# A change to a kernel

A Trainium2 kernel in raw Bass. Each change is traced through the code before it is run; then its result is given, and at the end why.

## The reference

~~~python
import numpy as np
import jax
import jax.numpy as jnp
def _softmax(x, axis=-1):
    return jax.nn.softmax(x, axis=axis)
def _gelu(x):
    return jax.nn.gelu(x, approximate=True)
def _silu(x):
    return jax.nn.silu(x)
def _sigmoid(x):
    return jax.nn.sigmoid(x)
def _layernorm(x, axis=-1, eps=1e-05):
    m = jnp.mean(x, axis=axis, keepdims=True)
    v = jnp.var(x, axis=axis, keepdims=True)
    return (x - m) / jnp.sqrt(v + eps)
def _scatter_add(tgt, idx, src, axis=0):
    return tgt.at[idx].add(src)
def _segment_sum(src, seg, n):
    return jax.ops.segment_sum(src, seg, n)
kernel_name = 'mk_gnn_ffn_d1_gnn_r32_4f9da9'
def setup_inputs(seed: int=0):
    np.random.seed(seed)
    _w = jnp.asarray
    def _rec_inputs():
        import jax
        import jax.numpy as jnp
        _gk = jax.random.key(seed)
        x = -0.0003713 + 1 * jax.random.normal(jax.random.fold_in(_gk, 1), (3125, 256), jnp.float32)
        _s = jax.random.randint(jax.random.fold_in(_gk, 2), (25000,), 0, 3125, jnp.int32)
        _d = jax.random.randint(jax.random.fold_in(_gk, 3), (25000,), 0, 3125, jnp.int32)
        _loop = jnp.arange(3125, dtype=jnp.int32)
        src = jnp.concatenate([_s, _d, _loop])
        dst = jnp.concatenate([_d, _s, _loop])
        _o = jnp.argsort(dst, stable=True)
        src = src[_o]
        dst = dst[_o]
        return (x, src, dst)
    x, src, dst = _rec_inputs()
    def _L0_gnn_setup():
        import jax, jax.numpy as jnp
        import numpy as np
        N_NODES = 50000
        N_EDGES = 25000
        D_IN = 256
        D_OUT = 256
        key = jax.random.key(seed)
        k_feat, k_src, k_dst, k_ws, k_wn, k_b = jax.random.split(key, 6)
        feat = jax.random.normal(k_feat, (N_NODES, D_IN), dtype=jnp.float32)
        src = jax.random.randint(k_src, (N_EDGES,), 0, N_NODES)
        dst = jax.random.randint(k_dst, (N_EDGES,), 0, N_NODES)
        scale = 1.0 / np.sqrt(D_IN)
        W_self = jax.random.normal(k_ws, (D_IN, D_OUT), dtype=jnp.float32) * scale
        W_neigh = jax.random.normal(k_wn, (D_IN, D_OUT), dtype=jnp.float32) * scale
        b = jnp.zeros((D_OUT,), dtype=jnp.float32)
        return {'feat': feat, 'W_self': W_self, 'W_neigh': W_neigh, 'b': b, 'src': src, 'dst': dst}
    _L0_gnn_all = _L0_gnn_setup()
    _L0_gnn_in = {k: v for k, v in _L0_gnn_all.items() if k in ('W_self', 'W_neigh', 'b')}
    del _L0_gnn_all
    def _L0_ffn_setup():
        import jax, jax.numpy as jnp
        import numpy as np
        B, S, H, F, E, K = (8, 128, 256, 512, 16, 2)
        EPS = 1e-05
        key = jax.random.key(seed)
        ks = jax.random.split(key, 9)
        sc = 0.02
        return {'x': jax.random.normal(ks[0], (B, S, H), dtype=jnp.float32), 'gate_w': jax.random.normal(ks[1], (H, E), dtype=jnp.float32) * sc, 'gate_b': jnp.zeros((E,), dtype=jnp.float32), 'w1': jax.random.normal(ks[2], (E, H, F), dtype=jnp.float32) * sc, 'b1': jnp.zeros((E, F), dtype=jnp.float32), 'w2': jax.random.normal(ks[3], (E, F, H), dtype=jnp.float32) * sc, 'b2': jnp.zeros((E, H), dtype=jnp.float32), 'gamma': jnp.ones((H,), dtype=jnp.float32), 'beta': jnp.zeros((H,), dtype=jnp.float32)}
    _L0_ffn_all = _L0_ffn_setup()
    _L0_ffn_in = {k: v for k, v in _L0_ffn_all.items() if k in ('gate_w', 'gate_b', 'w1', 'b1', 'w2', 'b2', 'gamma', 'beta')}
    del _L0_ffn_all
    return {'x': x, 'src': src, 'dst': dst, 'L0_gnn_W_self': _L0_gnn_in['W_self'], 'L0_gnn_W_neigh': _L0_gnn_in['W_neigh'], 'L0_gnn_b': _L0_gnn_in['b'], 'L0_ffn_gate_w': _L0_ffn_in['gate_w'], 'L0_ffn_gate_b': _L0_ffn_in['gate_b'], 'L0_ffn_w1': _L0_ffn_in['w1'], 'L0_ffn_b1': _L0_ffn_in['b1'], 'L0_ffn_w2': _L0_ffn_in['w2'], 'L0_ffn_b2': _L0_ffn_in['b2'], 'L0_ffn_gamma': _L0_ffn_in['gamma'], 'L0_ffn_beta': _L0_ffn_in['beta']}
def reference(x, src, dst, L0_gnn_W_self, L0_gnn_W_neigh, L0_gnn_b, L0_ffn_gate_w, L0_ffn_gate_b, L0_ffn_w1, L0_ffn_b1, L0_ffn_w2, L0_ffn_b2, L0_ffn_gamma, L0_ffn_beta):
    import jax
    import jax.numpy as jnp
    def _L0_gnn_ref(feat, W_self, W_neigh, b, src, dst):
        import jax, jax.numpy as jnp
        import numpy as np
        N_NODES = 50000
        N_EDGES = 25000
        D_IN = 256
        D_OUT = 256
        n = feat.shape[0]
        msg = feat[src]
        agg = jax.ops.segment_sum(msg, dst, num_segments=n)
        deg = jax.ops.segment_sum(jnp.ones_like(dst, dtype=feat.dtype), dst, num_segments=n)
        h_neigh = agg / jnp.maximum(deg, 1.0)[:, None]
        out = feat @ W_self + h_neigh @ W_neigh + b
        return out
    def _L0_ffn_ref(x, gate_w, gate_b, w1, b1, w2, b2, gamma, beta):
        import jax, jax.numpy as jnp
        import numpy as np
        B, S, H, F, E, K = (8, 128, 256, 512, 16, 2)
        EPS = 1e-05
        gate_logits = x @ gate_w + gate_b
        topk_vals, topk_idx = jax.lax.top_k(gate_logits, K)
        topk_w = jax.nn.softmax(topk_vals, axis=-1)
        h = jax.nn.relu(jnp.einsum('bsh,ehf->bsef', x, w1) + b1)
        expert_out = jnp.einsum('bsef,efh->bseh', h, w2) + b2
        sel = jnp.take_along_axis(expert_out, topk_idx[:, :, :, None], axis=2)
        moe = jnp.sum(topk_w[..., None] * sel, axis=2)
        y = x + moe
        mu = jnp.mean(y, axis=-1, keepdims=True)
        var = jnp.var(y, axis=-1, keepdims=True)
        return (y - mu) / jnp.sqrt(var + EPS) * gamma + beta
    x = x + _L0_gnn_ref(_layernorm(x, axis=-1), L0_gnn_W_self, L0_gnn_W_neigh, L0_gnn_b, src, dst)
    x = x + _L0_ffn_ref(_layernorm(x, axis=-1)[None], L0_ffn_gate_w, L0_ffn_gate_b, L0_ffn_w1, L0_ffn_b1, L0_ffn_w2, L0_ffn_b2, L0_ffn_gamma, L0_ffn_beta)[0]
    return x
_drawn_inputs = setup_inputs
def setup_inputs(seed=0):
    import zlib
    import numpy as np
    out = dict(_drawn_inputs(seed))
    spreads = {'L0_gnn_b': (0.0, 0.1),
     'L0_ffn_gate_b': (0.0, 0.286),
     'L0_ffn_b1': (0.0, 0.8),
     'L0_ffn_b2': (0.0, 0.269),
     'L0_ffn_gamma': (1.0, 0.2),
     'L0_ffn_beta': (0.0, 0.1)}
    factors = {}
    for name, (base, spread) in spreads.items():
        noise = np.random.default_rng([zlib.crc32(name.encode()), seed]).standard_normal(out[name].shape)
        drawn = base * np.exp(spread * noise) if base else spread * noise
        out[name] = jnp.asarray(drawn.astype(out[name].dtype))
    for name, factor in factors.items():
        out[name] = (out[name] * factor).astype(out[name].dtype)
    return out
~~~

## The kernel

This version passes the check below. Parts that the changes do not touch are left out, as marked.

~~~python
import concourse.bass as bass
from concourse import mybir
from contextlib import ExitStack
N = 3125
D = 256
E = 53125
NEXP = 16
F = 512
EPS = 1e-5
P = 128
KC = D // P
FC = F // P
BT = 125
NB = N // BT
# ... lines 15 to 20 left out
QT = 4
PAIR = 2
# ... lines 23 to 34 left out
AGGW = N + P
# ... lines 36 to 38 left out
NITEM = NEXP + (2 * N - NEXP) // P
# ... lines 40 to 46 left out
PRO_AT = [sum(PRO[:c]) for c in range(len(PRO) + 1)]
NPRO = len(PRO)
# ... lines 49 to 53 left out
TAIL_AT = [sum(TAIL[:q]) for q in range(len(TAIL) + 1)]
NT = len(TAIL)
# ... lines 56 to 63 stand in the diff
    ACT = mybir.ActivationFunctionType
    AX = mybir.AxisListType
    ctx = ExitStack()
    with ctx:
        def sb(name, shape, dt=f32):
            return ctx.enter_context(nc.sbuf_tensor(name, shape, dt))
        def sem(name):
            return ctx.enter_context(nc.semaphore(name))
# ... lines 72 to 81 left out
        posf = sb("posf", [BT, NB, 2])
        oh2 = sb("oh2", [BT, NB, 2 * NEXP], f16)[:, :, :]
        places = sb("places", [BT, NB, 2], i32)[:, :, :]
        ident = sb("ident", [P, P])
        ident16 = sb("ident16", [P, P], f16)
        iotap = sb("iotap", [P, 1])
        mhalf = sb("mhalf", [P, 8])
        quads = sb("quads", [P, 3])
        quads_eps = sb("quads_eps", [P, 3])
        iota16 = sb("iota16", [P, P], f16)
        ones16 = sb("ones16", [P, P], f16)
        lower16 = sb("lower16", [BT, BT], f16)
        gw = sb("gw", [P, KC, NEXP])
# ... lines 95 to 104 stand in the diff
        epsr = sb("epsr", [BT, NB])
        items = sb("items", [1, NITEM + 4], i32)
        tok_of = sb("tok_of", [P, NITEM + 4], i32)
        meta_of = sb("meta_of", [P, NITEM + 4], i32)
        rstds = sb("rstds", [BT, NB])
        irregular = sb("irregular", [1, 1], i32)
        arena = sb("arena", [P, ARENA])
        at = [0]
        def part(words):
            a = at[0]
            at[0] += words
            assert at[0] <= ARENA, at[0]
            return arena[:, a:a + words]
# ... lines 118 to 121 left out
        X = w2_f[0:BT, 0:NB * D].rearrange("p (b d) -> p b d", d=D)
# ... lines 123 to 176 left out
        own = agg_f[0:BT, AGGW:AGGW + NB * D].rearrange("p (b d) -> p b d", d=D)
        row_tok = agg_f[0:BT, AGGW:AGGW + NB * D].bitcast(f16).rearrange("p (b v k c) -> p b v k c", v=2, k=2, c=P)[:, :, 0, :, :]
        row_blk = agg_f[0:BT, AGGW:AGGW + NB * D].bitcast(f16).rearrange("p (b v k c) -> p b v k c", v=2, k=2, c=P)[:, :, 1, :, :]
# ... lines 180 to 183 left out
        xtT = part(KC * BT).rearrange("p (k t) -> p k t", t=BT)
        stats = part(6)[0:BT, :]
        mv = part(4)[0:BT, :].rearrange("p (v s) -> p v s", s=2)
        nmr = part(2)[0:BT, :]
        sc = [part(1)[0:BT, :] for _ in range(2)]
# ... lines 189 to 213 stand in the diff
            w = W1 if c < 2 else W2
            return w[:, e, :, :, :].rearrange("p a k f -> p a (k f)")[:, :, (c % 2) * PIECE:(c % 2 + 1) * PIECE]
# ... lines 216 to 222 left out
        def weight_piece(n):
            e, c = divmod(n, 4)
            t, scale = (w1, WS1) if c < 2 else (w2, WS2)
# ... lines 226 to 229 left out
            place = piece_place(n)
            hi, lo = [place[:, a, :].rearrange("p (c d) -> p c d", c=2) for a in range(2)]
            return hi, lo, scale, there, stage_of(n)
        BK = NB * 2
        EQ = [0, 3, 6, 10, 13]
# ... lines 235 to 240 left out
        tile_of = part(BK)[0:BT, :].bitcast(i32)
# ... lines 242 to 295 left out
        PS = ctx.enter_context(nc.psum_tensor("PS", [P, 8, 512], f32))
# ... lines 297 to 300 left out
        p_deg = [PS[0:BT, 4 + v, D:D + 1] for v in range(2)]
        p_hT = [PS[:, v, 0:KC * P].rearrange("p (k t) -> p k t", t=P)[:, :, 0:BT] for v in range(2)]
        p_hw = [PS[0:BT, 2 + v, :] for v in range(4)]
        p_edges = [PS[:, 6 + h, 0:NSEG * P // 2].bitcast(f16) for h in range(2)]
        p_away = PS[0:1, 6, NSEG * P // 2:NSEG * P // 2 + 1]
        p_b1 = PS[:, 7, NSEG * P // 2:NSEG * P // 2 + NEXP * FC]
        p_fb = PS[:, 0, 0:D]
        p_fb_deg = PS[:, 1, 0:1]
        p_xT = PS[:, 6, 0:KC * P].rearrange("p (k t) -> p k t", t=P)
# ... lines 310 to 316 stand in the diff
        p_cnt = PS[:, 3, 0:NEXP]
        p_item = PS[0:1, 7, 2 * P:2 * P + NITEM]
        p_tok = PS[:, 1, 0:NITEM]
        p_blk = PS[:, 2, 0:NITEM]
        p_x16 = [PS[:, s, 0:256].bitcast(f16).rearrange("p (a k t) -> p a k t", a=2, k=KC) for s in range(2)]
        p_h = [PS[:, 2 + s, :] for s in range(2)]
        p_y = [PS[:, 4 + s, 0:D] for s in range(2)]
        p_sum = [PS[0:BT, (s + 4) % 8, :].rearrange("p (h d) -> p h d", d=D) for s in range(8)]
# ... lines 325 to 386 left out
        xx_stored = sem("xx_stored")
# ... lines 388 to 390 left out
        logits = sem("logits")
        logits_out = sem("logits_out")
# ... lines 393 to 404 left out
        gT_copied = sem("gT_copied")
        tail_loaded = sem("tail_loaded")
# ... lines 407 to 413 stand in the diff
        pos_made = sem("pos_made")
        rows_hot = sem("rows_hot")
        rows_scaled = sem("rows_scaled")
        counted = sem("counted")
# ... lines 418 to 449 left out
        DMA = 16
        def carry(engine):
            engine.sem_inc(waits_passed, 1)
        def counted_link(engine, signal, base):
            n = [0]
            def link(ins, alone=False):
                n[0] += 1
                ins.then_inc(signal, 1)
                engine.wait_ge(signal, base + n[0])
                if alone:
                    carry(engine)
            return link, n
        def rsqrt(v, link, var, tmp, y, eps=None):
# ... lines 463 to 485 left out
        def is_last(j):
            return isinstance(j, int) and j == NB - 1
        def is_late(j):
            return isinstance(j, int) and j >= NB - 2
        def x1_of(j):
# ... lines 491 to 498 stand in the diff
            if i < 1 or i > 21:
                return None
# ... lines 501 to 506 left out
        def _(sp):
            for c in range(NPRO):
                bs = slice(PRO_AT[c], PRO_AT[c + 1])
                for ps in HALVES:
                    sp.dma_start(X[ps, bs, :], x_b[ps, bs, :]).then_inc(x_loaded[c], DMA)
# ... lines 512 to 516 left out
            sp.sem_inc(xx_stored, DMA)
            sp.sem_inc(xh_stored, DMA)
            def xx_store(j):
                sp.wait_ge(x1_ready, j + 1)
                sp.wait_ge(xx_stored, DMA * (j + 1))
                sp.dma_start(out[j * BT:(j + 1) * BT, :], x1_of(j)).then_inc(xx_stored, DMA)
# ... lines 523 to 525 left out
            def weight_load(n):
                if n is None or n >= NPIECE:
                    return
                _, _, _, there, here = weight_piece(n)
# ... lines 530 to 557 left out
            def xb_load(q):
                bs = slice(TAIL_AT[q], TAIL_AT[q + 1])
                for ps in HALVES:
                    sp.dma_start(xb(bs.start, bs.stop)[ps], out_b[ps, bs, :]).then_inc(xb_loaded[q], DMA)
# ... lines 562 to 569 left out
            sp.dma_start(gamma_b, gamma.rearrange("(a d) -> a d", a=1).to_broadcast([BT, D])).then_inc(tail_loaded, DMA)
# ... lines 571 to 578 left out
            for q in range(NT):
                bs = slice(TAIL_AT[q], TAIL_AT[q + 1])
                for ps in HALVES:
                    sp.dma_start(Z[ps, bs, :, :], z_b[ps, bs, :, :]).then_inc(z_loaded[q], DMA)
            bs = slice(TAIL_AT[NT - 1], NB)
            sp.wait_ge(out_ready, 1)
            for ps in HALVES:
                sp.dma_start(out_b[ps, bs, :], Y[ps, bs, :]).then_inc(last_stored, DMA)
# ... lines 587 to 589 left out
        def _(pool):
# ... lines 591 to 614 left out
            def node_scales(c):
                bs = slice(PRO_AT[c], PRO_AT[c + 1])
                y, t0, t1 = rstd0[:, bs], tmp0[0][:, bs], tmp0[1][:, bs]
                link, _ = counted_link(pool, rsqrt_steps, 7 * c)
# ... lines 619 to 665 left out
            link, _ = counted_link(pool, rsqrt_steps, 7 * NPRO)
# ... lines 667 to 702 left out
            def row_scales(q):
                s, n = q % 2, TAIL[q]
                y, t0, t1 = rstd3[s][:, 0:n], tmp3[0][:, 0:n], tmp3[1][:, 0:n]
                link, _ = counted_link(pool, scale_steps, 5 * q)
# ... lines 707 to 715 left out
            def add_out(q):
                bs = slice(TAIL_AT[q], TAIL_AT[q + 1])
                pool.wait_ge(normed, q + 1)
                pool.wait_ge(xb_loaded[q], 2 * DMA)
                for ps in HALVES:
                    g.dma_start(out_b[ps, bs, :], Y[ps, bs, :], accum_op=ALU.add).then_inc(out_stored, DMA)
# ... lines 722 to 727 left out
        def _(act):
# ... lines 729 to 740 left out
            a.activation(wsn[:, 0, :, :], wsnf, ACT.Copy, scale=WSS).then_inc(wsn_hi, 1)
            def A_evict(j, s):
# ... lines 743 to 748 left out
                a.activation(AT[j % 2][:, :, QT * GD * s:QT * GD * s + n * GD].rearrange("p h (g l) -> p h g l", l=GD),
                             (p_A0[s % 2] if j == 0 else p_A[(BQ * j + s) % 4])[:, 0:n * BT].rearrange("p (g h l) -> p h g l", h=NB, l=GD), ACT.Copy).then_inc(A_out, 1)
            for k in range(NB + 3):
                b = k
                if b < NB:
                    if b in PRO_AT:
                        act.wait_ge(x_stats, PRO_AT.index(b) + 1)
                    a.activation(H[:, b, :], X[:, b, :], ACT.Identity, bias=nmr0[:, b:b + 1], scale=rstd0[:, b:b + 1]).then_inc(h_made, 1)
                b = k - 1
                if 0 <= b < NB:
# ... lines 759 to 761 left out
                    a.activation(hT[b % 4][:, 0, :, 0:BT], p_hT[b % 2], ACT.Copy).then_inc(hT_hi, 1)
                if b == TURN_WINDOWS_BEFORE + 1:
                    act.wait_ge(edges_turned, 1)
                    for h in range(2):
                        a.activation(edges[:, :, h, :], p_edges[h].rearrange("p (q u) -> p q u", u=QT), ACT.Copy).then_inc(edges_out, 1)
                    a.activation(b1T[:, :], p_b1, ACT.Copy).then_inc(b1_out, 1)
                b = k - 3
                if 0 <= b < NB:
                    act.wait_ge(hw_summed, b + 1)
                    a.activation(HW[0:BT, b, 0:D], p_hw[b % 4][:, D:2 * D], ACT.Copy).then_inc(hw_hi, 1)
# ... lines 772 to 775 left out
            def xt_make(j):
# ... lines 777 to 781 left out
                    act.wait_ge(xtT_made, j)
                    act.wait_ge(xt_lo, j - 1)
# ... lines 784 to 798 stand in the diff
            def xt_high(j):
                act.wait_ge(xt_made, j + 1)
                act.wait_ge(xh_stored, DMA * (j + 1))
                a.activation(xh[0:BT, 0, :], xt_of(j), ACT.Copy).then_inc(xt_hi, 1)
            def xtT_out(j):
                act.wait_ge(xtT_made, j + 2)
                to, of = (xtT2, p_xT2) if is_last(j) else (xtT, p_xT)
                a.activation(to, of[:, :, 0:BT], ACT.Copy).then_inc(xtT_copied, 1)
            def weight_high(n):
                if n is None:
                    return
                hi, _, scale, _, stage = weight_piece(n)
# ... lines 811 to 813 left out
                a.activation(hi, stage, ACT.Copy, scale=scale).then_inc(w_hi, 1)
            act.wait_ge(loop_open, 1)
            for i in range(NB):
# ... lines 817 to 827 left out
                A_evict(i + 1, 3)
                weight_high(slot_piece(i, 2))
# ... lines 830 to 848 stand in the diff
            act.wait_ge(delta, 1)
            a.activation(ratio[:, :], ratio[:, :], ACT.Exp).then_inc(ratio_made, 1)
            def x_out(s, m):
# ... lines 852 to 854 left out
                a.activation(xT[:, s % 2, :, :, :], p_x16[s % 2], ACT.Copy).then_inc(x16_copied, 1)
# ... lines 856 to 864 left out
            def high(s, m):
# ... lines 866 to 868 left out
                a.activation(hh[:, s % 2, :], hr[:, s % 2, :], ACT.Copy).then_inc(hi_split, 1)
            def weigh(s, m):
# ... lines 871 to 874 left out
                a.activation(yo[:, s, :], p_y[s % 2], ACT.Copy).then_inc(yo_ready, 1)
            act.wait_ge(items_ready, 1)
            act.sem_inc(relu_done, 2)
            act.sem_inc(yo_ready, 2)
            act.sem_inc(x16_copied, 4)
# ... lines 880 to 883 left out
            for n in range(-3, NITEM):
                act_step(n)
                if n == 9:
                    act.wait_ge(gates_made, 1)
                    for c in (0, 64):
                        a.activation(G3[:, :, c:c + GK], gates, ACT.Copy).then_inc(g3_hi, 1)
            for lo in range(0, NB, 8):
                hi = min(lo + 8, NB)
                act.wait_ge(gT_made, lo // 8 + 1)
                a.activation(gT[:, lo:hi, 0:BT], p_gT[:, lo:hi, 0:BT], ACT.Copy).then_inc(gT_copied, 1)
# ... lines 894 to 906 left out
        def _(pe):
# ... lines 908 to 938 left out
            def build_quad(j, s):
                m = BQ * j + s
                if j == 0:
                    to = p_A0[s % 2]
                    if s >= 2:
                        pe.wait_ge(A_out, s - 1)
                else:
                    to = p_A[m % 4]
# ... lines 947 to 973 left out
            pe.sem_inc(xtT_made, 1)
# ... lines 975 to 989 left out
            def aggregate(j, s):
# ... lines 991 to 995 left out
                    t.matmul(p_agg[j % 2], AT[j % 2][0:BT, h, :], HW[0:BT, h, D:HS - 1], start=(h == 0), stop=False)
                    ins = t.matmul(p_agg[j % 2][:, 0:D], AT[j % 2][0:BT, h, :], HW[0:BT, h, 0:D], start=False, stop=(h == NB - 1))
# ... lines 998 to 1017 stand in the diff
                for k in range(KC):
                    ins = t.transpose(to[:, k, 0:BT], xt_of(j)[:, k * P:(k + 1) * P], ident[0:BT, 0:BT])
                ins.then_inc(xtT_made, 1)
            def gate(j):
                pe.wait_ge(xtT_copied, j + 1)
                if is_last(j):
                    to, rows = p_lg2, xtT2
# ... lines 1025 to 1037 stand in the diff
            pe.wait_ge(cleared, 3)
            for i in range(NB):
                for s in range(BQ):
# ... lines 1041 to 1043 left out
                    if i == NB - 1:
                        if s == 1:
                            turn_xt(NB - 3)
                        if s == 3:
                            gate(NB - 3)
# ... lines 1049 to 1074 stand in the diff
                    ins = t.matmul(p_blk, row_blk[:, b, k, :], eq[:, j // QT, :, j % QT], start=(j == 0), stop=(j == BK - 1))
                ins.then_inc(chunk_done, 1)
# ... lines 1077 to 1108 left out
            pe.sem_inc(l1_done, 2)
            pe.sem_inc(l2_done, 2)
# ... lines 1111 to 1153 left out
        def _(dve):
# ... lines 1155 to 1205 left out
            def onehots(q):
                if q >= ORING:
                    dve.wait_ge(tiles_done, QT * (q - ORING + 1))
                rows = 2 * QT // PAIR
# ... lines 1210 to 1239 left out
            with dve.If(flag == 1):
# ... lines 1241 to 1244 left out
                dve.sem_inc(fb_added, 1)
# ... lines 1246 to 1279 left out
            dve.sem_inc(loop_open, 1)
# ... lines 1281 to 1285 left out
            def weight_low(n):
                if n is None:
                    return
                hi, lo, scale, _, stage = weight_piece(n)
                dve.wait_ge(w_hi, n + 1)
                v.scalar_tensor_tensor(lo, stage, scale, hi, ALU.mult, ALU.subtract).then_inc(w_lo, 1)
            def x1_norm(j):
# ... lines 1293 to 1296 left out
                v.scalar_tensor_tensor(x1, p_x1[j % 2], deg[:, 1:2], own[:, j, :], ALU.mult, ALU.add).then_inc(x1_made, 1)
# ... lines 1298 to 1305 left out
                    rsqrt_column(v, link, mv[:, j % 2, 1:2], scaled_var, tmp[0], rstds[:, j:j + 1])
                    v.scalar_tensor_tensor(nmr[:, j % 2:j % 2 + 1], mv[:, j % 2, 0:1], -1.0, rstds[:, j:j + 1], ALU.mult, ALU.mult).then_inc(late_scaled, 1)
# ... lines 1308 to 1393 stand in the diff
                    onehots(q)
# ... lines 1395 to 1436 stand in the diff
            link(v.tensor_reduce(itemf.rearrange("p (b k) -> p b k", k=2), at_e, AX.X, ALU.add))
            link(v.tensor_tensor(item16.rearrange("p q u -> p (q u)")[:, 0:BK], itemf, tile_of, ALU.add))
            for c in range(len(EQ) - 1):
                qs = slice(EQ[c], EQ[c + 1])
# ... lines 1441 to 1447 stand in the diff
                if c == 2:
                    dve.wait_ge(item_T, 1)
                    v.tensor_copy(items[:, 0:NITEM], p_item).then_inc(items_ready, 1)
            dve.wait_ge(items_ready, 1)
            first_expert = dve.value_load(items[0:1, 0:1], min_val=0, max_val=NEXP - 1)
            dve.wait_ge(chunk_done, len(EQ) - 1)
# ... lines 1454 to 1456 left out
            v.tensor_scalar(tok_of[:, 0:NITEM], tok_of[:, 0:NITEM], 1, None, ALU.logical_shift_right).then_inc(tok_of_made, 1)
            link(v.tensor_scalar(skip, slot_id, 0.5, float(SKIP), ALU.is_lt, ALU.mult))
            v.scalar_tensor_tensor(meta_of[:, 0:NITEM], slot_id, -2.0 * BT - 1.0, skip, ALU.add, ALU.add).then_inc(meta_of_made, 1)
            for c, (w, src_f, scale) in enumerate(((W1, wstg4, WS1), (W2, wstg3, WS2))):
                dve.wait_ge(last_hi, c + 1)
                whl = w[:, NEXP - 1, :, :, :].rearrange("p a k f -> p a (k f)")
                v.scalar_tensor_tensor(whl[:, 1, :], src_f, scale, whl[:, 0, :], ALU.mult, ALU.subtract).then_inc(last_lo, 1)
# ... lines 1464 to 1478 left out
            def gate_low():
                dve.wait_ge(g3_hi, 2)
                v.tensor_tensor(G3[:, :, 32:32 + GK], gates, G3[:, :, 0:GK], ALU.subtract).then_inc(g3_made, 1)
# ... lines 1482 to 1493 left out
            def split(s, m):
                n = 4 * m + s
                dve.wait_ge(hi_split, n + 1)
                v.tensor_tensor(hl[:, s % 2, :], hr[:, s % 2, :], hh[:, s % 2, :], ALU.subtract).then_inc(h_split, 1)
            dve.wait_ge(last_lo, 2)
            dve.wait_ge(w_lo, NPIECE)
            dve.sem_inc(h_split, 2)
# ... lines 1501 to 1512 left out
            v.tensor_tensor(b2s[64:96, :], b2f[64:96, :], b2s[64:96, :], ALU.subtract).then_inc(b2_made, 1)
# ... lines 1514 to 1566 left out
~~~

## The check

Each version is built for the chip and then run in the instruction-level simulator with its race detector on. The run must end, and the outputs must be finite and agree with the reference within bounds. A version can fail by a data race, a semaphore race, a deadlock, NaN or inf, wrong values, a read of memory that it has not written, or a refusal by the build. The simulator fills memory that was never written with NaN and refuses most reads of bytes that still belong to an earlier tile.

## Change 1, to the kernel above

~~~diff
--- before.py
+++ after.py
@@ -56,8 +56,15 @@
 PIECES = [(b, min(b + 2, TAIL_AT[q + 1])) for q in range(NT) for b in range(TAIL_AT[q], TAIL_AT[q + 1], 2)]
 GK = NEXP + 1
 PSPLIT = 112
-ROW_SETS = [(0, 5), (5, 10), (10, 15), (15, 20), (20, 23)]
-SET_AT = {hi: c for c, (_, hi) in enumerate(ROW_SETS)}
+SETS = 5
+SETB = NB // SETS
+LOGITS_IN = {7: 0, 12: 1, 17: 2, 22: 3}
+INDEX_IN = {8: 0, 13: 1, 18: 2, 22: 3}
+HOT_IN = {9: 0, 14: 1, 19: 2, 23: 3}
+PLACE_IN = {10: 0, 15: 1, 20: 2, 23: 3}
+ROWS_IN = {11: 0, 16: 1, 21: 2, 24: 3}
+TOKENS_IN = {12: 0, 17: 1, 22: 2}
+BLOCKS_IN = {13: 0, 18: 1, 23: 2}
 def build(nc, x, src, dst, w_self, w_neigh, gnn_b, gate_w, gate_b, w1, b1, w2, b2, gamma, beta, out):
     f32, f16, i32, u32 = mybir.dt.float32, mybir.dt.float16, mybir.dt.int32, mybir.dt.uint32
     ALU = mybir.AluOpType
@@ -95,10 +102,6 @@
         gb_b = sb("gb_b", [BT, NEXP])
         beta_b = sb("beta_b", [BT, D])
         b1T = sb("b1T", [P, NEXP * FC])
-        lg = sb("lg", [BT, NEXP])
-        m8 = sb("m8", [BT, 8])
-        i8 = sb("i8", [BT, 8], u32)
-        ohs = [sb(f"ohs{v}", [BT, NEXP], f16) for v in range(2)]
         cum = sb("cum", [BT, NEXP], f16)
         tok2 = sb("tok2", [BT, 2])
         ratio = sb("ratio", [BT, NB])
@@ -189,25 +192,21 @@
         deg = part(2)[0:BT, :]
         _, *tmp = [stats[:, c:c + 1] for c in range(3)]
         scaled_var = part(3)[0:BT, :]
-        picked = part(2 * NEXP)[0:BT, :].rearrange("p (k e) -> p k e", e=NEXP)
-        rowi = picked.rearrange("p k e -> p (k e)")[:, 0:10].bitcast(i32).rearrange("p (b k) -> p b k", k=2)
-        idx2, pos2, row2 = [part(2)[0:BT, :] for _ in range(3)]
-        rowi2 = part(2)[0:BT, :].bitcast(i32)
+        rowi = part(2 * SETB)[0:BT, :].bitcast(i32).rearrange("p (b k) -> p b k", k=2)
+        row16 = part(SETB)[0:BT, :].bitcast(f16).rearrange("p (b k) -> p b k", k=2)
         block1 = part(NB)[0:BT, :]
         last_x1 = agg_f[0:BT, NB * P // 2:NB * P // 2 + D]
         xtT2 = agg_f[:, NB * P // 2 + D:NB * P // 2 + D + KC * BT].rearrange("p (k t) -> p k t", t=BT)
         def set_parts(c):
-            lo, hi = ROW_SETS[c]
-            n = hi - lo
-            words = own[:, lo, :]
-            lgs = words[:, 0:n * NEXP].rearrange("p (b e) -> p b e", e=NEXP)
-            tops = words[:, 80:80 + n * 8].rearrange("p (b e) -> p b e", e=8)
-            idxs = words[:, 120:120 + n * 8].bitcast(u32).rearrange("p (b e) -> p b e", e=8)
-            ids = words[:, 160:160 + n * 2].rearrange("p (b k) -> p b k", k=2)
-            hots = words[:, 170:170 + n * NEXP // 2].bitcast(f16).rearrange("p (b e) -> p b e", e=NEXP)
+            words = own[:, SETB * c, :]
+            lgs = words[:, 0:SETB * NEXP].rearrange("p (b e) -> p b e", e=NEXP)
+            tops = words[:, 80:80 + SETB * 8].rearrange("p (b e) -> p b e", e=8)
+            idxs = words[:, 120:120 + SETB * 8].bitcast(u32).rearrange("p (b e) -> p b e", e=8)
+            ids = words[:, 160:160 + SETB * 2].rearrange("p (b k) -> p b k", k=2)
+            hots = words[:, 170:170 + SETB * NEXP // 2].bitcast(f16).rearrange("p (b e) -> p b e", e=NEXP)
             sums = words[:, 210:210 + NEXP]
-            picks = words[:, 0:n * 2 * NEXP].rearrange("p (b k e) -> p b k e", k=2, e=NEXP)
-            return lo, hi, n, lgs, tops, idxs, ids, hots, sums, picks
+            picks = words[:, 0:SETB * 2 * NEXP].rearrange("p (b k e) -> p b k e", k=2, e=NEXP)
+            return slice(SETB * c, SETB * (c + 1)), lgs, tops, idxs, ids, hots, sums, picks
         oh = [oh_extra] + [w1_f[:, LASTW + v * P * QT:LASTW + (v + 1) * P * QT].bitcast(f16).rearrange("p (r j u) -> p r j u", j=P, u=PAIR) for v in range(2)]
         def piece_place(n):
             e, c = divmod(n, 4)
@@ -310,7 +309,6 @@
         p_lgs = PS[0:BT, 7, 0:5 * NEXP].rearrange("p (b e) -> p b e", e=NEXP)
         p_lg1 = PS[0:BT, 3, 0:NEXP]
         p_lg2 = PS[0:BT, 2, 2 * P:2 * P + NEXP]
-        p_pos = PS[0:BT, 7, 2 * P:2 * P + NEXP]
         p_poss = PS[0:BT, 7, 2 * P:2 * P + 5 * NEXP].rearrange("p (b e) -> p b e", e=NEXP)
         p_xT2 = PS[:, 0, 0:KC * P].rearrange("p (k t) -> p k t", t=P)
         p_gT = PS[0:96, 0:4, :].rearrange("p n w -> p (n w)").bitcast(f16).rearrange("p (b t) -> p b t", t=P)
@@ -407,7 +405,7 @@
         ohs_made = sem("ohs_made")
         b1_copied = sem("b1_copied")
         cum_made = sem("cum_made")
-        cols_made = sem("cols_made")
+        placed = sem("placed")
         delta = sem("delta")
         ratio_made = sem("ratio_made")
         diag_r_made = sem("diag_r_made")
@@ -491,8 +489,6 @@
             return last_x1 if is_last(j) else own[:, j, :]
         def xt_of(j):
             return xt2[0:BT, j % 2, :]
-        SET_OF = {b: c for c, (lo, hi) in enumerate(ROW_SETS) for b in range(lo, hi)}
-        NSETS = len(ROW_SETS)
         block = ctx.enter_context(nc.Block())
         SLOTS = 3
         def slot_piece(i, r):
@@ -784,15 +780,14 @@
                 a.activation(xt_of(j), x1_of(j), ACT.Identity, bias=nmr[:, j % 2:j % 2 + 1],
                              scale=rstds[:, j:j + 1]).then_inc(xt_made, 1)
             def scale_tokens(c):
-                lo, hi = ROW_SETS[c]
+                bs = slice(SETB * c, SETB * (c + 1))
                 act.wait_ge(rows_hot, c + 1)
                 for k in range(2):
-                    ins = a.activation(row_tok[:, lo:hi, k, :], row_blk[:, lo:hi, k, :], ACT.Copy, scale=tok2[:, k:k + 1])
+                    ins = a.activation(row_tok[:, bs, k, :], row_blk[:, bs, k, :], ACT.Copy, scale=tok2[:, k:k + 1])
                 ins.then_inc(rows_scaled, 1)
             def scale_blocks(c):
-                lo, hi = ROW_SETS[c]
                 act.wait_ge(rows_scaled, 2 * c + 1)
-                for b in range(lo, hi):
+                for b in range(SETB * c, SETB * (c + 1)):
                     rb = row_blk[:, b, :, :]
                     ins = a.activation(rb, rb, ACT.Copy, scale=float(b + 1))
                 ins.then_inc(rows_scaled, 1)
@@ -830,19 +825,20 @@
                 A_evict(i + 1, 4)
                 A_evict(i + 1, 5)
                 A_evict(i + 1, 6)
-                if i - 3 in SET_AT and i < NB - 1:
-                    scale_tokens(SET_AT[i - 3])
-                if i - 4 in SET_AT and i < NB - 1:
-                    scale_blocks(SET_AT[i - 4])
+                if i in TOKENS_IN:
+                    scale_tokens(TOKENS_IN[i])
+                if i in BLOCKS_IN:
+                    scale_blocks(BLOCKS_IN[i])
             xt_make(NB - 2)
             xtT_out(NB - 2)
             xt_high(NB - 2)
-            scale_blocks(NSETS - 2)
+            scale_tokens(SETS - 2)
+            scale_blocks(SETS - 2)
             xt_make(NB - 1)
             xtT_out(NB - 1)
             xt_high(NB - 1)
-            scale_tokens(NSETS - 1)
-            scale_blocks(NSETS - 1)
+            scale_tokens(SETS - 1)
+            scale_blocks(SETS - 1)
             for c, (w, src_f, scale) in enumerate(((W1, wstg4, WS1), (W2, wstg3, WS2))):
                 act.wait_ge(last_loaded, 2 * DMA)
                 a.activation(w[:, NEXP - 1, 0, :, :].rearrange("p k f -> p (k f)"), src_f, ACT.Copy, scale=scale).then_inc(last_hi, 1)
@@ -998,20 +994,15 @@
                 if s == BQ - 1:
                     ins.then_inc(agg_done, 1)
             def place_set(c):
-                _, _, n, _, _, _, _, hots, _, _ = set_parts(c)
+                hots = set_parts(c)[5]
                 pe.wait_ge(ohs_made, c + 1)
                 pe.wait_ge(cum_made, c + 1)
-                t.matmul(p_poss[:, 0:n, :], lower16[:, :], hots, start=True, stop=False)
-                t.matmul(p_poss[:, 0:n, :], ones16[0:BT, 0:BT], cum[:, :].unsqueeze(1).to_broadcast([BT, n, NEXP]), start=False, stop=False)
-                for b in range(n - 1):
-                    ins = t.matmul(p_poss[:, b + 1:n, :], ones16[0:BT, 0:BT], hots[:, b:b + 1, :].to_broadcast([BT, n - 1 - b, NEXP]),
-                                   start=False, stop=(b == n - 2))
+                t.matmul(p_poss, lower16[:, :], hots, start=True, stop=False)
+                t.matmul(p_poss, ones16[0:BT, 0:BT], cum[:, :].unsqueeze(1).to_broadcast([BT, SETB, NEXP]), start=False, stop=False)
+                for b in range(SETB - 1):
+                    ins = t.matmul(p_poss[:, b + 1:SETB, :], ones16[0:BT, 0:BT], hots[:, b:b + 1, :].to_broadcast([BT, SETB - 1 - b, NEXP]),
+                                   start=False, stop=(b == SETB - 2))
                 ins.then_inc(pos_made, 1)
-            def place(j):
-                pe.wait_ge(ohs_made, NSETS + j - NB + 3)
-                pe.wait_ge(cum_made, NSETS + j - NB + 3)
-                t.matmul(p_pos, lower16[:, :], ohs[is_last(j)][:, :], start=True, stop=False)
-                t.matmul(p_pos, ones16[0:BT, 0:BT], cum[:, :], start=False, stop=True).then_inc(pos_made, 1)
             def turn_xt(j):
                 pe.wait_ge(xt_made, j + 1)
                 to = p_xT2 if is_last(j) else p_xT
@@ -1025,13 +1016,14 @@
                 elif is_late(j):
                     to, rows = p_lg1, xtT
                 else:
-                    c = SET_OF[j]
-                    lo = ROW_SETS[c][0]
-                    to, rows = p_lgs[:, j - lo, :], xtT
+                    c = j // SETB
+                    to, rows = p_lgs[:, j - SETB * c, :], xtT
+                    pass_of = NB - 1 if j == NB - 3 else j + 2
                     if c >= 1:
                         pe.wait_ge(logits_out, c)
-                    if c >= 1 and j > lo:
-                        pe.wait_ge(cum_made, c + 1)
+                    done = [s for i, s in PLACE_IN.items() if i <= pass_of]
+                    if done:
+                        pe.wait_ge(cum_made, max(done) + 2)
                 for k in range(KC):
                     ins = t.matmul(to, rows[:, k, :], gw[:, k, :], start=(k == 0), stop=(k == KC - 1))
                 ins.then_inc(logits, 1)
@@ -1049,26 +1041,30 @@
                         if s == 5:
                             turn_xt(NB - 2)
                         continue
-                    if s == 2 and i - 3 in SET_AT:
-                        place_set(SET_AT[i - 3])
+                    if i in PLACE_IN and s == (5 if PLACE_IN[i] == SETS - 2 else 2):
+                        place_set(PLACE_IN[i])
                     if s == 2 and i >= 2:
                         turn_xt(i - 2)
                 if 2 <= i < NB - 1:
                     gate(i - 2)
             gate(NB - 2)
-            place_set(NSETS - 1)
             turn_xt(NB - 1)
-            place(NB - 2)
             gate(NB - 1)
-            place(NB - 1)
+            hots = set_parts(SETS - 1)[5]
+            pe.wait_ge(ohs_made, SETS)
+            pe.wait_ge(cum_made, SETS)
             t.matmul(p_cnt, ones16[0:BT, :], cum[:, :], start=True, stop=False)
-            t.matmul(p_cnt, ones16[0:BT, :], ohs[1][:, :], start=False, stop=True).then_inc(counted, 1)
+            for b in range(SETB):
+                ins = t.matmul(p_cnt, ones16[0:BT, :], hots[:, b, :], start=False, stop=(b == SETB - 1))
+            ins.then_inc(counted, 1)
+            place_set(SETS - 1)
             pe.wait_ge(item_cols, 1)
             t.transpose(p_item, scr[0:NITEM, 0:1], ident[0:NITEM, 0:NITEM]).then_inc(item_T, 1)
-            pe.wait_ge(cols_made, 3)
-            pe.wait_ge(rows_scaled, 2 * len(ROW_SETS))
+            pe.wait_ge(rows_scaled, 2 * SETS - 2)
             for c in range(len(EQ) - 1):
                 pe.wait_ge(eq_made, c + 1)
+                if c == len(EQ) - 2:
+                    pe.wait_ge(rows_scaled, 2 * SETS)
                 for j in range(EQ[c] * QT, min(EQ[c + 1] * QT, BK)):
                     b, k = divmod(j, 2)
                     t.matmul(p_tok, row_tok[:, b, k, :], eq[:, j // QT, :, j % QT], start=(j == 0), stop=(j == BK - 1))
@@ -1308,86 +1304,71 @@
             def xt_low(j):
                 dve.wait_ge(xt_hi, j + 1)
                 v.tensor_tensor(xh[0:BT, 1, :], xt_of(j), xh[0:BT, 0, :], ALU.subtract).then_inc(xt_lo, 1)
-            def set_logits(c):
-                lo, hi, n, lgs, tops, _, _, _, _, _ = set_parts(c)
-                dve.wait_ge(logits, hi)
-                dve.wait_ge(xx_stored, DMA * (lo + 2))
-                v.tensor_tensor(lgs, p_lgs[:, 0:n, :], gb_b[:, :].unsqueeze(1).to_broadcast([BT, n, NEXP]), ALU.add).then_inc(logits_out, 1)
+            def set_logits(c, lo=0, hi=SETB):
+                _, lgs, tops, _, _, _, _, _ = set_parts(c)
+                dve.wait_ge(logits, SETB * c + hi)
+                dve.wait_ge(xx_stored, DMA * (SETB * c + 2))
+                v.tensor_tensor(lgs[:, lo:hi, :], p_lgs[:, lo:hi, :], gb_b[:, :].unsqueeze(1).to_broadcast([BT, hi - lo, NEXP]), ALU.add).then_inc(logits_out, 1)
                 dve.wait_ge(logits_out, c + 1)
-                for b in range(n):
+                for b in range(lo, hi):
                     ins = v.max(tops[:, b, :], lgs[:, b, :])
                 link(ins)
-            def set_pick(c):
-                lo, hi, n, lgs, tops, idxs, ids, hots, _, _ = set_parts(c)
-                v.tensor_tensor(ratio[:, lo:hi], tops[:, :, 1], tops[:, :, 0], ALU.subtract)
-                for b in range(n):
+            def set_index(c, lo=0, hi=SETB):
+                _, lgs, tops, idxs, _, _, _, _ = set_parts(c)
+                for b in range(lo, hi):
                     ins = v.max_index(idxs[:, b, :], tops[:, b, :], lgs[:, b, :])
                 link(ins)
+            def late_top(j, p):
+                c, b = divmod(j, SETB)
+                _, lgs, tops, idxs, _, _, _, _ = set_parts(c)
+                dve.wait_ge(logits, j + 1)
+                link(v.tensor_tensor(lgs[:, b, :], p, gb_b[:, :], ALU.add))
+                link(v.max(tops[:, b, :], lgs[:, b, :]))
+                link(v.max_index(idxs[:, b, :], tops[:, b, :], lgs[:, b, :]))
+            def set_ratio(c):
+                bs, _, tops, _, _, _, _, _ = set_parts(c)
+                return v.tensor_tensor(ratio[:, bs], tops[:, :, 1], tops[:, :, 0], ALU.subtract)
+            def set_hot(c):
+                bs, _, _, idxs, ids, hots, _, _ = set_parts(c)
                 link(v.tensor_copy(ids, idxs[:, :, 0:2]))
-                o = oh2[:, lo:hi, :].rearrange("p b (k e) -> p b k e", k=2)
-                link(v.tensor_tensor(o, iota16[0:BT, 0:NEXP].unsqueeze(1).unsqueeze(1).to_broadcast([BT, n, 2, NEXP]),
-                                     ids.unsqueeze(3).to_broadcast([BT, n, 2, NEXP]), ALU.is_equal))
+                o = oh2[:, bs, :].rearrange("p b (k e) -> p b k e", k=2)
+                link(v.tensor_tensor(o, iota16[0:BT, 0:NEXP].unsqueeze(1).unsqueeze(1).to_broadcast([BT, SETB, 2, NEXP]),
+                                     ids.unsqueeze(3).to_broadcast([BT, SETB, 2, NEXP]), ALU.is_equal))
                 v.tensor_tensor(hots, o[:, :, 0, :], o[:, :, 1, :], ALU.add).then_inc(ohs_made, 1)
-            def set_place(c):
-                lo, hi, n, _, _, _, _, hots, sums, picks = set_parts(c)
-                o = oh2[:, lo:hi, :].rearrange("p b (k e) -> p b k e", k=2)
+            def set_picks(c):
+                bs, _, _, _, _, _, _, picks = set_parts(c)
                 dve.wait_ge(pos_made, c + 1)
                 dve.wait_ge(ohs_made, c + 1)
-                v.tensor_tensor(picks, o, p_poss[:, 0:n, :].unsqueeze(2).to_broadcast([BT, n, 2, NEXP]), ALU.mult)
+                return v.tensor_tensor(picks, oh2[:, bs, :].rearrange("p b (k e) -> p b k e", k=2),
+                                       p_poss.unsqueeze(2).to_broadcast([BT, SETB, 2, NEXP]), ALU.mult)
+            def set_posf(c):
+                bs, _, _, _, _, _, _, picks = set_parts(c)
+                return v.tensor_reduce(posf[:, bs, :], picks, AX.X, ALU.add)
+            def set_place(c):
+                _, _, _, _, _, hots, sums, _ = set_parts(c)
+                set_picks(c)
                 link(v.tensor_reduce(sums, hots.rearrange("p b e -> p e b"), AX.X, ALU.add))
                 v.tensor_tensor(cum[:, :], cum[:, :], sums, ALU.add).then_inc(cum_made, 1)
-                link(v.tensor_reduce(posf[:, lo:hi, :], picks, AX.X, ALU.add))
-            def gate_out(j):
-                dve.wait_ge(logits, j + 1)
-                link(v.tensor_tensor(lg[:, :], p_lg2 if is_last(j) else p_lg1, gb_b[:, :], ALU.add))
-                link(v.max(m8[:, :], lg[:, :]))
-                ins = v.tensor_tensor(ratio[:, j:j + 1], m8[:, 1:2], m8[:, 0:1], ALU.subtract)
-                if is_last(j):
-                    ins.then_inc(delta, 1)
-                link(v.max_index(i8[:, :], m8[:, :], lg[:, :]))
-                link(v.tensor_copy(idx2[:, :], i8[:, 0:2]))
-            dve.sem_inc(cols_made, 1)
+                set_posf(c).then_inc(placed, 1)
+            def set_rows(c):
+                bs = slice(SETB * c, SETB * (c + 1))
+                link(v.tensor_scalar(rowi, places[:, bs, :], P - 1, None, ALU.bitwise_and))
+                link(v.tensor_copy(row16[:, :, 0:2], rowi))
+                dve.wait_ge(xx_stored, DMA * (min(SETB * (c + 1), NB - 1) + 1))
+                v.tensor_tensor(row_blk[:, bs, :, :], iota16[0:BT, :].unsqueeze(1).unsqueeze(1).to_broadcast([BT, SETB, 2, P]),
+                                row16[:, :, 0:2].unsqueeze(3).to_broadcast([BT, SETB, 2, P]), ALU.is_equal).then_inc(rows_hot, 1)
+            def set_row(c):
+                bs = slice(SETB * c, SETB * (c + 1))
+                dve.wait_ge(placed, c + 1)
+                link(v.tensor_copy(places[:, bs, :], posf[:, bs, :]))
+                set_rows(c)
             v.memset(cum[:, :], 0.0).then_inc(cum_made, 1)
-            def pick(j):
-                o = oh2[:, j:j + 1, :].rearrange("p b (k e) -> p (b k) e", k=2)
-                link(v.tensor_tensor(o, iota16[0:BT, 0:NEXP].unsqueeze(1).to_broadcast([BT, 2, NEXP]),
-                                     idx2[:, :].unsqueeze(2).to_broadcast([BT, 2, NEXP]), ALU.is_equal))
-                v.tensor_tensor(ohs[is_last(j)][:, :], o[:, 0, :], o[:, 1, :], ALU.add).then_inc(ohs_made, 1)
-            def place_rows(j):
-                o = oh2[:, j:j + 1, :].rearrange("p b (k e) -> p (b k) e", k=2)
-                posi2 = places[:, j:j + 1, :].rearrange("p b k -> p (b k)")
-                dve.wait_ge(pos_made, NSETS + j - NB + 3)
-                dve.wait_ge(ohs_made, NSETS + j - NB + 3)
-                link(v.tensor_tensor(picked[:, :, :], o, p_pos.unsqueeze(1).to_broadcast([BT, 2, NEXP]), ALU.mult))
-                if not is_last(j):
-                    v.tensor_tensor(cum[:, :], cum[:, :], ohs[0][:, :], ALU.add).then_inc(cum_made, 1)
-                link(v.tensor_reduce(pos2[:, :], picked[:, :, :], AX.X, ALU.add))
-                dve.wait_ge(cols_made, j - NB + 3)
-                if not is_last(j):
-                    dve.wait_ge(xx_stored, DMA * (j + 2))
-                link(v.tensor_copy(posi2, pos2[:, :]))
-                link(v.tensor_scalar(rowi2[:, :], posi2, P - 1, None, ALU.bitwise_and))
-                link(v.tensor_copy(row2[:, :], rowi2[:, :]))
-                for k in range(2):
-                    v.tensor_scalar(row_tok[:, j:j + 1, k, :].rearrange("p b c -> p (b c)"), iota16[0:BT, :],
-                                    row2[:, k:k + 1], tok2[:, k:k + 1], ALU.is_equal, ALU.mult)
-                for k in range(2):
-                    ins = v.tensor_scalar(row_blk[:, j:j + 1, k, :].rearrange("p b c -> p (b c)"), iota16[0:BT, :],
-                                          row2[:, k:k + 1], block1[:, j:j + 1], ALU.is_equal, ALU.mult)
-                ins.then_inc(cols_made, 1)
-            def row_set(c):
-                bs = slice(*ROW_SETS[c])
-                n = bs.stop - bs.start
-                link(v.tensor_copy(places[:, bs, :], posf[:, bs, :]))
-                link(v.tensor_scalar(rowi[:, 0:n, :], places[:, bs, :], P - 1, None, ALU.bitwise_and))
-                link(v.tensor_copy(posf[:, bs, :], rowi[:, 0:n, :]))
-                dve.wait_ge(xx_stored, DMA * (bs.stop + 1))
-                v.tensor_tensor(row_blk[:, bs, :, :], iota16[0:BT, :].unsqueeze(1).unsqueeze(1).to_broadcast([BT, n, 2, P]),
-                                posf[:, bs, :].unsqueeze(3).to_broadcast([BT, n, 2, P]), ALU.is_equal).then_inc(rows_hot, 1)
             for i in range(NB):
                 todo = batches_of(i + 1)
                 for q in todo[0:3]:
                     onehots(q)
+                if i == NB - 1:
+                    set_row(SETS - 2)
                 if i >= 1:
                     x1_norm(i - 1)
                 for q in todo[3:4]:
@@ -1395,42 +1376,44 @@
                 weight_low(slot_piece(i, 0))
                 for q in todo[4:5]:
                     onehots(q)
-                if i - 2 in SET_AT:
-                    set_logits(SET_AT[i - 2])
+                if i in LOGITS_IN:
+                    set_logits(LOGITS_IN[i])
+                if i in INDEX_IN:
+                    set_index(INDEX_IN[i])
+                    set_ratio(INDEX_IN[i])
+                if i in HOT_IN:
+                    set_hot(HOT_IN[i])
                 weight_low(slot_piece(i, 1))
                 if i >= 2:
                     xt_low(i - 2)
                 for q in todo[5:6]:
                     onehots(q)
-                if i - 2 in SET_AT:
-                    set_pick(SET_AT[i - 2])
-                if i - 3 in SET_AT:
-                    set_place(SET_AT[i - 3])
-                    row_set(SET_AT[i - 3])
+                if i in ROWS_IN and i < NB - 1:
+                    set_row(ROWS_IN[i])
                 weight_low(slot_piece(i, 2))
                 for q in todo[6:]:
                     onehots(q)
-            set_logits(NSETS - 1)
-            set_pick(NSETS - 1)
+                if i in PLACE_IN:
+                    set_place(PLACE_IN[i])
+            set_logits(SETS - 1, 0, SETB - 2)
+            set_index(SETS - 1, 0, SETB - 2)
             x1_norm(NB - 1)
-            gate_out(NB - 2)
-            pick(NB - 2)
-            set_place(NSETS - 1)
-            row_set(NSETS - 1)
-            place_rows(NB - 2)
-            gate_out(NB - 1)
-            pick(NB - 1)
-            place_rows(NB - 1)
+            late_top(NB - 2, p_lg1)
+            late_top(NB - 1, p_lg2)
+            set_hot(SETS - 1)
             dve.wait_ge(counted, 1)
             dve.wait_ge(agg_done, NB)
             link(v.tensor_scalar(cnti, p_cnt, P - 1.0, None, ALU.add))
             link(v.tensor_scalar(cnti, cnti, P.bit_length() - 1, None, ALU.logical_shift_right))
             link(v.tensor_copy(ntile, cnti))
-            v.tensor_scalar(tile_of.rearrange("p (b k) -> p b k", k=2), places, P.bit_length() - 1, None, ALU.logical_shift_right)
+            link(set_picks(SETS - 1))
+            set_posf(SETS - 1).then_inc(placed, 1)
             link(v.tensor_tensor_scan(pincl, ones16[:, 0:NEXP], ntile, 0.0, ALU.mult, ALU.add))
             link(v.tensor_tensor(tile0, pincl, ntile, ALU.subtract))
+            dve.wait_ge(placed, SETS)
+            link(v.tensor_copy(places[:, NB - SETB:NB, :], posf[:, NB - SETB:NB, :]))
+            v.tensor_scalar(tile_of.rearrange("p (b k) -> p b k", k=2), places, P.bit_length() - 1, None, ALU.logical_shift_right)
             ohf = oh2.rearrange("p b (k e) -> p b k e", k=2)
-            dve.wait_ge(ohs_made, NSETS + 2)
             link(v.tensor_copy(tile016, tile0))
             link(v.tensor_tensor(at_e, ohf, tile016[0:BT, :].unsqueeze(1).unsqueeze(1).to_broadcast([BT, NB, 2, NEXP]), ALU.mult))
             v.memset(item16[:, EQ[-1] - 1, 2:QT], FAR)
@@ -1441,7 +1424,10 @@
                 n = qs.stop - qs.start
                 v.tensor_tensor(eq[:, qs, :, :], table[0:BT, 0:NITEM, :].unsqueeze(1).to_broadcast([BT, n, NITEM, QT]),
                                 item16[:, qs, :].unsqueeze(2).to_broadcast([BT, n, NITEM, QT]), ALU.is_equal).then_inc(eq_made, 1)
-                if c == 0:
+                if c == 1:
+                    set_ratio(SETS - 1).then_inc(delta, 1)
+                    dve.wait_ge(delta, 1)
+                    set_rows(SETS - 1)
                     link(v.tensor_scalar(upto, pincl, iotap[:, :], None, ALU.is_le))
                     link(v.tensor_reduce(scr[:, 2:3], upto, AX.X, ALU.add))
                     v.tensor_scalar_min(scr[:, 0:1], scr[:, 2:3], float(NEXP - 1)).then_inc(item_cols, 1)
~~~

### Trace

1. Hunks in order.
 - Constants: `ROW_SETS`/`SET_AT` become `SETS = 5`, `SETB = 5` and pass tables. The last set is now blocks 20-24.
 - Buffers: `lg, m8, i8, ohs`, `picked`, `idx2`, `pos2`, `row2`, `rowi2` go. `rowi` gets a part of its own and `row16` is new.
 - `set_parts(c)` lays `lgs, tops, idxs, ids, hots, sums, picks` in the 256 words of `own[:, 5c, :]`.
 - PSUM: `p_pos` goes. Semaphore `cols_made` is replaced by `placed`.
 - ACT: `scale_tokens`/`scale_blocks` move to `TOKENS_IN`/`BLOCKS_IN` and the tail.
 - PE: `place_set`, the waits in `gate`, and the order of `p_cnt` and the last `place_set`. `rows_scaled` waits become 8, then 10.
 - DVE: new helpers, a new loop order, and a tail in which `set_ratio(SETS - 1)`, `delta` and `set_rows(SETS - 1)` sit inside the `eq` loop at `c == 1`.

2. Space. `row16` is `part(5)` bitcast to f16: 10 halves, so shape (5, 2). `rowi` is 10 words for (5, 2) in i32. More parts go than arrive, and the two `ohs` and three small tiles go. No space question remains.

3. Logits in bank 7. `p_lgs` is columns 0-79 and `p_poss` is 256-335, both in bank 7. PE must not write one while DVE reads the other. First trips: `gate(4)` runs in pass 6, and DVE `set_logits(0)` in pass 7 waits `logits` 5. `gate(5)` in pass 7 waits `logits_out` 1. Middle: `place_set(0)` runs in pass 10; `gate(8)` in that pass has `done = [0]` and waits `cum_made` 2. That increment follows `set_picks(0)` and the linked `tensor_reduce` on DVE, so the read of `p_poss` is over. Last: `gate(21)`, pass 23, waits `cum_made` 5, and `gate(22)` uses pass 24 and also waits 5. `place_set(c)` waits `ohs_made` c+1, which comes after `logits_out` c+1. The bank is ordered.

4. Can pass 23 hang? DVE does `set_hot(3)` before `todo[5:6]`; PE calls `place_set(3)` at s = 5, after ohs_made 4; DVE `set_place(3)` ends pass 23 and gives `cum_made` 5. PE reaches `gate(21)` only after the quads. Nothing DVE does in between waits for `gate(21)`, because `set_logits(4, 0, 3)` comes after the loop. No cycle shows.

5. Tail on PE. `gate(23)` writes `p_lg1` (bank 3) and `gate(24)` writes `p_lg2` (bank 2). `p_cnt` also lies in bank 3, columns 0-15. Does it overwrite `p_lg1` before DVE reads? PE waits `ohs_made` 5, given by `set_hot(4)`, after both `late_top` calls. `cum_made` 5 is one memset plus four `set_place`. `place_set(4)` then writes bank 7 while DVE reads bank 3. `p_item` shares columns with `p_poss`, but the transpose waits `item_cols`, which is later on DVE than `link(set_picks(SETS - 1))`. Ordered.

6. `rows_scaled`. ACT order is tokens(0), blocks(0), and so on to tokens(4), blocks(4): values 1 to 10. `scale_blocks(c)` waits 2c+1. PE waits 8, then 10 at the last chunk. `rows_hot` 4 comes at the top of DVE pass 24, and `rows_hot` 5 inside the `eq` loop. At `c == 2` DVE waits `item_T`, which needs `item_cols` from `c == 1`, so the PE waits do not block it.

7. `own` overwritten by rows. `set_rows(c)` waits `xx_stored` 16·(min(5c+5, 24)+1): c = 0 gives 96. Block j is stored at 16·(j+2), so block 4 gives 96. For c = 4 it is 400, block 23; block 24 lives in `last_x1`. `row_blk` of block 5c covers words 128-255, over `hots` (170-209). PE has read `hots` once `pos_made` is met, and the count matmuls precede it. This is covered.

8. Overlap inside `set_parts`. `picks` is words 0 to 5·2·16 = 160. `lgs` is 0-79, `tops` 80-119, `idxs` 120-159. So `picks` destroys `tops`. Is every read of `tops` earlier? Sets 0-3: `set_ratio(INDEX_IN[i])` in passes 8, 13, 18, 22; `set_place` in 10, 15, 20, 23. Ratio is first, so the values are right.

9. Set 4. After the loop: `set_logits(4, 0, 3)`, `set_index(4, 0, 3)`, two `late_top`, `set_hot(4)`. None calls `set_ratio`, and the old `gate_out` that wrote `ratio[:, j:j + 1]` from `m8` is gone. Then `link(set_picks(SETS - 1))` writes words 0-159 of `own[:, 20, :]`. Only later, at `c == 1`, `set_ratio(SETS - 1).then_inc(delta, 1)` reads `tops[:, :, 1]` and `tops[:, :, 0]`, words 81+8b and 80+8b. Does any line rewrite `tops` in between? The printed ones do not: `set_posf`, `tensor_tensor_scan`, `places`, `tile_of`, `at_e`, `eq` name other buffers, as far as their definitions are shown. The read is ordered after the write by the wait in `link(set_picks(SETS - 1))`, so no race is reported; it simply finds picks.

10. What is read. `picks` index is 32b + 16k + e. Words 80, 81 are block 22, k = 1, experts 0, 1; 88, 89 are experts 8, 9; 96, 97 are block 23, k = 0, experts 0, 1; and so on. Each is one-hot times the rank of the token within that expert. Where neither expert is chosen the difference is 0, so the ratio becomes exp(0) = 1 and the weights are equal. Where expert 1 or 9 is chosen, the difference is the rank itself.

11. Size of the rank. By block 20 there are 2500 tokens with two picks each: 5000 over 16 experts, a mean near 312. `p_poss` includes `cum`, so ranks are in the hundreds unless an expert is rare. `a.activation(ratio[:, :], ratio[:, :], ACT.Exp)` then computes exp of several hundred. Fp32 overflows near 88.7, so inf appears. The true differences are never positive, so the original never met this. With 125 tokens, five word pairs and about one token in sixteen choosing a given expert in a slot, such an entry is close to certain. The lines that turn `ratio` into gates are left out; a usual r/(1+r) would give NaN, while 1 - 1/(1+r) would stay finite and wrong.

12. Weighing. Semaphores, banks and rows hold. The fault is `tops` of set 4 overwritten by `picks` before `set_ratio(SETS - 1)`, on every schedule. Blocks 20-24 get wrong gate weights, with inf from Exp on the way. The forecast is inf or NaN; plain wrong values are the second possibility, should the unseen gate lines absorb the inf.

Verdict before the run: it produces NaN or inf (chance of passing: 3 in 100).

### Result

The version produced NaN or inf.

~~~text
NonfiniteError: dt.float32@ratio_set:[[25, 125], [1, 25]]_acted has 6 nonfinite elements, 0.192%
~~~

## Trying a fix

Steps 8 to 11 found this fault. `ratio_set` with shape [125, 25] is `ratio`, and `_acted` matches the `ACT.Exp` on it: six of its 3125 values (0.192%) are nonfinite. `set_ratio(SETS - 1)` must read `tops` before `set_picks(SETS - 1)`.

~~~diff
--- before.py
+++ after.py
@@ -1401,5 +1401,7 @@
             late_top(NB - 2, p_lg1)
             late_top(NB - 1, p_lg2)
+            set_ratio(SETS - 1).then_inc(delta, 1)
             set_hot(SETS - 1)
+            dve.wait_ge(delta, 1)
             dve.wait_ge(counted, 1)
             dve.wait_ge(agg_done, NB)
@@ -1426,6 +1428,4 @@
                                 item16[:, qs, :].unsqueeze(2).to_broadcast([BT, n, NITEM, QT]), ALU.is_equal).then_inc(eq_made, 1)
                 if c == 1:
-                    set_ratio(SETS - 1).then_inc(delta, 1)
-                    dve.wait_ge(delta, 1)
                     set_rows(SETS - 1)
                     link(v.tensor_scalar(upto, pincl, iotap[:, :], None, ALU.is_le))
~~~

All five blocks' `tops` are complete after the linked `late_top` calls, and the `delta` wait now orders their read before `picks` is written. `delta` still rises once. ACT reaches its `delta` wait only after `scale_tokens(SETS - 1)` has waited for `rows_hot` 5, so the earlier signal drops no order there. No space is added. The remaining risk is a second fault in the reordered tail or left-out lines that the inf hid. Chance of passing: 88 in 100.

The patched version passed the check.

The run confirms that reading `tops` before `set_picks(SETS - 1)` removes the nonfinite values and that no second fault the check can see was hidden. The patched version was not run on a chip. The patch cures the fault. It gives up the placement of the last set's ratio inside the `eq` loop and keeps the rest of the change. No run tested the moved `delta` wait alone. Sets 0 to 3 need no such move, since they form their ratio before their `picks` are written.

## Why change 1 failed

Slices carved from the same words hold one value at a time, so every read of `tops` must precede the write of `picks` in its row. The rule comes from the code: the layout and the program order on one engine. Before the change, `set_pick` formed `ratio` before `set_place` wrote `picks`, and the last two blocks used `m8`, a buffer of its own. A chip would compute the same wrong ratios (not run).

The trace in hindsight. The trace's forecast was right. Steps 8 and 9 decided it, and steps 10 and 11 followed the ranks to the overflow in Exp. Step 11's remark on `r/(1+r)` was a guess about left-out gate lines; the result settles only that the Exp result is already nonfinite. Step 11's share of one token in sixteen, over five word pairs and 125 tokens, would give about 39 overflowing entries if every such rank passed 88.7. The run reported six, so the estimate holds as to whether an overflow occurs, not as to how many. Step 9 rested on partly unseen buffer definitions. The patched version reads `tops` before `picks` and before every later write of the tail, so its pass does not rule out a further overwrite by a buffer whose definition is left out; that `picks` overwrites `tops` is shown by the printed slices.

To carry over. When a change delays a read of a scratch slice, as `set_ratio` is moved behind `set_picks` here, compare the word ranges of every slice carved from that row and check that nothing written in between overlaps it.
